# A change to a kernel

A Trainium2 kernel in raw Bass. Each change is traced through the code before it is run; then its result is given, and at the end why.

## The inputs

From the reference program:

~~~python
kernel_name = 'mk_macaron_d2_jaxref_r8_a78b52'
~~~

The reference program's inputs, by name, type and shape:

~~~text
L0_attn_x: float32 [16, 256, 128]
L0_attn_qkv_w: float32 [384, 128]
L0_attn_qkv_b: float32 [384]
L0_attn_out_w: float32 [128, 128]
L0_attn_out_b: float32 [128]
L0_ffn_wqkv: float32 [2, 128, 1536]
L0_ffn_q_scale: float32 [2, 64]
L0_ffn_k_scale: float32 [2, 64]
L0_ffn_wo: float32 [2, 512, 128]
L0_ffn_ln_g: float32 [2, 128]
L0_ffn_ln_b: float32 [2, 128]
L0_ffn_w1: float32 [2, 128, 682]
L0_ffn_b1: float32 [2, 682]
L0_ffn_w2: float32 [2, 341, 128]
L0_ffn_b2: float32 [2, 128]
L1_attn_qkv_weight: float32 [384, 128]
L1_attn_proj_weight: float32 [128, 128]
L1_attn_proj_bias: float32 [128]
L1_ffn_wr: float32 [128, 8]
L1_ffn_br: float32 [8]
L1_ffn_w1: float32 [8, 128, 512]
L1_ffn_b1: float32 [8, 512]
L1_ffn_w2: float32 [8, 512, 128]
L1_ffn_b2: float32 [8, 128]
~~~

## The kernel

This version passes the check below. Parts that the changes do not touch are left out, as marked.

~~~python
from contextlib import ExitStack
import numpy as np
import concourse.bass as bass
from concourse import mybir
F32 = mybir.dt.float32
I32 = mybir.dt.int32
F32R = mybir.dt.float32r
BF16 = mybir.dt.bfloat16
ALU = mybir.AluOpType
ACT = mybir.ActivationFunctionType
AX = mybir.AxisListType.X
SEQS, T, D = 16, 256, 128
LANES = 2
TILES = T // 128
P = 128
# ... lines 16 to 18 left out
HC = 3
DEPTH = 2
QK_SCALE = 8.0
ITEMS = DEPTH * SEQS
# ... lines 23 to 94 left out
    before = (p < f).astype(np.float32)
# ... lines 96 to 99 left out
    at, n = {}, 0
    for k, v in parts.items():
        at[k] = (n, n + v.shape[1])
        n += v.shape[1]
    return np.concatenate([v.astype(np.float32) for v in parts.values()], 1), at
def build(nc, io, at):
    ctx = ExitStack()
    with ctx:
        def sb(name, shape, dt=F32, on=ctx):
            return on.enter_context(nc.sbuf_tensor(name, shape, dt))
        def sem(name):
            return ctx.enter_context(nc.semaphore(name))
        lanes = range(LANES)
        PS = ctx.enter_context(nc.psum_tensor("psum", [P, 8, 512], F32))
        R = [PS[:, 4 * L:4 * L + 4, :] for L in lanes]
        X = sb("x_all", [P, SEQS, T])
        cen = [sb(f"centered{L}", [P, T]) for L in lanes]
        sqr = [sb(f"squared{L}", [P, T]) for L in lanes]
# ... lines 118 to 143 left out
        tab = sb("rot_tables", [P, DEPTH, 2, TILES, 2, DH])
# ... lines 145 to 154 left out
        lnb = sb("ln_b", [P, DEPTH])
        lng = sb("ln_g", [P, DEPTH])
        b1 = sb("b1", [P, DEPTH, 2 * HC])
        b2 = sb("b2", [P, DEPTH])
# ... lines 159 to 163 left out
        FW = 3 * INNER + 4 * P + 2 * HC * P + HC * P
# ... lines 165 to 173 left out
        scl = sqs[:, 0:8 * DH].rearrange("p (l g c d) -> p l g c d", l=DEPTH, g=2, c=2)
        with ExitStack() as ffn_small:
# ... lines 176 to 178 left out
            G = sb("gelu", [P, HC, T], F32, ffn_small)
            U = sb("gated", [P, HC, T], F32, ffn_small)
# ... lines 181 to 183 left out
        before = sb("rows_before", [P, P])
# ... lines 185 to 190 left out
        with ExitStack() as ffn_only:
            fw = sb("ffn_w", [P, DEPTH, FW - 3 * INNER], F32, ffn_only)
            qw_hi = sb("qkv_w_hi", [P, DEPTH, 3 * INNER], F32R, ffn_only)
            qw_lo = sb("qkv_w_lo", [P, DEPTH, 3 * INNER], F32R, ffn_only)
            Y = sb("y_all", [P, SEQS, T + 1], F32, ffn_only)
# ... lines 196 to 203 left out
        ycen, ocen = cen
# ... lines 205 to 223 left out
        mh = [work[1][:, 2048 + 512 * n:2560 + 512 * n] for n in range(3)]
        mq = [work[1][:, 3584 + 512 * n:4096 + 512 * n] for n in range(2)]
        yin = work[1][:, 0:TT * D].rearrange("p (t d) -> p t d", d=D)
        wbuf = [work[0][:, EW * n:EW * (n + 1)] for n in range(5)]
        xtile = [sb(f"tile_x{n}", [P, HX]) for n in range(XT)]
        xT = [sb(f"tile_xT{n}", [P, P]) for n in range(2)]
        gT = [sqs[:, 512 * n:512 * n + 512].rearrange("p (c t) -> p c t", c=EC) for n in range(3)]
        ysum = [work[1][:, 4608 + D * n:4608 + D * (n + 1)] for n in range(2)]
        yrow = [work[1][:, 4864 + D * n:4864 + D * (n + 1)] for n in range(4)]
        o1, o2, o3 = 0, 4 * P, 4 * P + 2 * HC * P
        xin = work[0][:, 0:4096].rearrange("p (n d) -> p n d", d=D)
        rest = [fw[:, l, :] for l in range(DEPTH)]
        raw_qkv = work[1][:, 6 * INNER:12 * INNER].rearrange("p (l n) -> p l n", l=2)
        lq = [work[n][:, 0:T] for n in range(2)] + [work[0][:, 6 * T:7 * T]]
        lcen = [cen[0][:, :], cen[1][:, :], work[1][:, 6 * T:7 * T]]
        lkv = [work[n][:, T:3 * T] for n in range(2)]
        lB = [work[n][:, 3 * T:4 * T] for n in range(2)]
        lden = [work[n][:, 4 * T:5 * T] for n in range(2)]
        lout = [work[n][:, 5 * T:6 * T] for n in range(2)]
        part = lambda name: stage[:, at[name][0]:at[name][1]]
        W2, B1, B2 = EF, EF + EC * P, EF + EC * P + EC
        bank = lambda n: R[n // 4][:, n % 4, :]
        x_done = sem("x_done")
        x_loaded, w_loaded, small_loaded, c_loaded = sem("x_loaded"), sem("w_loaded"), sem("small_loaded"), sem("c_loaded")
        ready, xT_ready, xT_sb = sem("ready"), sem("xT_ready"), sem("xT_sb")
        lbw, fold, chain = sem("lbw"), sem("fold"), sem("chain")
        f_y0, f_h, f_qk, f_cp, f_sq, f_cos, f_sin, f_sum, f_ss, f_ssm, f_rn, f_nrm = [sem(f"ffn_{n}") for n in
            ("y0", "h_split", "qk", "qk_sb", "sq", "cos", "sin", "rot", "ss", "ss_max", "rnorm", "qk_norm")]
        f_vsb, f_kT, f_qT, f_kb, f_qsb, f_s, f_smax, f_mlo, f_mT, f_mTs = [sem(f"ffn_{n}") for n in
# ... lines 253 to 260 stand in the diff
        lw_loaded, ew_loaded, id_ready, blank = sem("lw_loaded"), sem("ew_loaded"), sem("id_ready"), sem("blank_rows")
        m_mean, m_cen, m_sq, m_var, m_rstd, m_h = [sem(f"moe_{n}") for n in
            ("mean", "centered", "squared", "var", "rstd", "normed")]
        m_routed, m_score, m_rows, m_pick, m_rank, m_base, m_pos, m_tab = [sem(f"moe_{n}") for n in
            ("routed", "score", "rows", "pick", "rank", "base", "position", "tiles")]
        m_scat = [sem(f"moe_scattered{n}") for n in range(3)]
        m_xt, m_xT, m_up, m_g, m_down, m_y, m_yT = [sem(f"moe_{n}") for n in
            ("tile_t", "tile_T", "up", "gelu", "down", "y", "y_T")]
        m_xin = [sem(f"moe_tile_in{n}") for n in range(XT)]
        m_xrow = sem("moe_x_rows")
        m_yout = [sem(f"moe_y_out{n}") for n in range(4)]
        m_back = [sem(f"moe_back{n}") for n in range(BACK)]
        a_zero, a_mean, a_cen, a_sq, a_var, a_rstd, a_norm, a_h, a_qk, a_hi, a_split = [sem(f"attn_{n}") for n in
            ("zero", "mean", "centered", "squared", "var", "rstd", "normed", "h_split", "qk", "qk_hi", "qk_split")]
        a_v, a_vs, a_s, a_smax, a_m, a_mT, a_madd, a_st, a_p, a_o, a_oTs = [sem(f"attn_{n}") for n in
            ("v", "v_sb", "s", "s_max", "m_split", "mT", "m_added", "st", "p", "o", "oT_sb")]
        a_rows, a_on, a_oT, a_ocs, a_proj = [sem(f"attn_{n}") for n in
            ("o_rows", "o_norm", "o_cols", "o_cols_sb", "proj")]
        l_mean, l_cen, l_sq, l_var, l_rstd, l_norm, l_qkv, l_relu = [sem(f"lin_{n}") for n in
            ("mean", "centered", "squared", "var", "rstd", "normed", "qkv", "relu")]
        l_kv, l_mask, l_o, l_rec, l_on, l_proj = [sem(f"lin_{n}") for n in
            ("kv", "masked", "o", "rec", "o_norm", "proj")]
        def free(eng, done, n):
            if n > 0:
                eng.wait_ge(done, n)
        def halves():
            return ((slice(0, 64), slice(0, T)), (slice(64, P), slice(1, T + 1)))
        def rows_done(i):
            return i + 1 if i < PAIRS else PAIRS + 2 * (i - PAIRS + 1)
        def front_banks(i):
            return (0, 1, 4 + i % 2, 2 + i % 2) if i < PAIRS else (7, 7, 6, 1)
        def by_half(banks):
# ... lines 293 to 298 stand in the diff
            return io["consts"][:, at[name][0]:at[name][1]]
        block_ = ctx.enter_context(nc.Block())
        N_C = 5 + 12
        N_W = 6 + HEADS
        N_SMALL = 26
        N_EW = 2 * NE + 2
        h_area = [nc.dram_tensor(f"h_area{n}", (SLOTS, (HW, HX)[n]), F32).ap() for n in range(2)]
        out_rows = io["out"].rearrange("b t d -> (b t) d")
        y_tokens = nc.dram_tensor("y_tokens", (AREA + SLOTS, D), F32).ap()
        @block_.sync
        def _(sp):
            x_t = io["x"].rearrange("b (n p) d -> p (b n) d", p=P)
            for q in range(4):
                sp.dma_start(xin[:, 8 * q:8 * q + 8, :], x_t[:, 8 * q:8 * q + 8, :]).then_inc(x_loaded, 16)
            sp.wait_ge(ready, 4)
            for l in range(DEPTH):
                sp.dma_start(raw_qkv[:, l, :], io["wqkv"][l]).then_inc(w_loaded, 16)
                r = rest[l]
                for h in range(HEADS):
                    g, q = h // 4, h % 4
                    sp.dma_start(r[32 * q:32 * q + 32, 2 * g * P:(2 * g + 2) * P].rearrange("p (z n) -> p z n", z=2),
                                 io["wo"][l][h * DH:(h + 1) * DH, :].rearrange("(z p) n -> p z n", z=2)).then_inc(w_loaded, 16)
                for g in range(2):
                    a = o2 - o1 + g * HC * P
                    sp.dma_start(r[:, a:a + HID], io["w1"][l][:, g * HID:(g + 1) * HID]).then_inc(w_loaded, 16)
                for c in range(HC):
                    n = min(P, HID - c * P)
                    a = o3 - o1 + c * P
                    sp.dma_start(r[0:n, a:a + P], io["w2"][l][c * P:c * P + n, :]).then_inc(w_loaded, 16)
            sp.wait_ge(x_done, 1)
# ... lines 329 to 342 left out
            sp.wait_ge(x_done, SEQS * 3)
# ... lines 344 to 370 left out
        def load_small(eng):
            n = 0
            def load(dst, src):
                nonlocal n
                n += 1
                eng.dma_start(dst, src, allow_slow_non_contiguous=True).then_inc(small_loaded, 16)
            load(raw_qk[:, :], io["attn_w"][:, 0:8 * P])
            load(aw_vo[:, :], io["attn_w"][:, 8 * P:10 * P])
            for g, name in enumerate(("bias_q", "bias_k")):
# ... lines 380 to 387 left out
            load(b2[:, :], io["b2"].rearrange("l p -> p l"))
            for l in range(DEPTH):
                for g in range(2):
                    for c in range(HC):
                        m = min(P, HID - c * P)
                        load(b1[0:m, l, g * HC + c:g * HC + c + 1],
# ... lines 394 to 398 left out
        def _(pool):
            for l in range(DEPTH):
                pool.memset(rest[l], 0.0).then_inc(ready, 1)
# ... lines 402 to 411 left out
            pool.memset(ones64[:, :], 1.0).then_inc(ready, 1)
            pool.memset(Y[:, :, :], 0.0).then_inc(ready, 1)
            pool.iota(ids[:, :], [[P, TT]], base=0, channel_multiplier=1).then_inc(id_ready, 1)
            pool.iota(spare[:, :], [[P, SLOTS // P]], base=AREA, channel_multiplier=1).then_inc(id_ready, 1)
            def ffn(f):
                def sines(i, t):
                    l, _ = layer_of(i)
                    a = rA[:, t, :].rearrange("p (g h d) -> p g h d", g=2, h=HEADS)
                    b = rB[:, t, :].rearrange("p (g h d) -> p g h d", g=2, h=HEADS)
                    pool.wait_ge(f_cp, 2 * i + t + 1)
                    for h in range(2):
                        o_, i_ = slice(32 * h, 32 * h + 32), slice(32 - 32 * h, 64 - 32 * h)
                        last = pool.tensor_tensor(b[:, :, :, o_], a[:, :, :, i_],
                                                  tab[:, l, 1, t, :, o_].unsqueeze(2).to_broadcast([P, 2, HEADS, 32]),
                                                  ALU.mult)
                    last.then_inc(f_sin, 1)
                def rotated(i, t):
                    pool.wait_ge(f_sin, 2 * i + t + 1)
                    pool.wait_ge(f_cos, 2 * i + t + 1)
                    pool.tensor_tensor(rC[:, t, :], rC[:, t, :], rB[:, t, :], ALU.add).then_inc(f_sum, 1)
                def normed(s):
                    n = f * SEQS + s
                    free(pool, f_sum, 2 * (f * ITEMS + s - 1))
                    pool.wait_ge(o_rstd, n + 1)
                    for h, (r, c) in enumerate(halves()):
                        pool.tensor_tensor(Y[r, s, c], ocen[r, :], osq[r, :], ALU.mult).then_inc(f_y0, 1)
                        pool.wait_ge(f_y0, 2 * n + h + 1)
                def split_h(i):
                    l, s = layer_of(i)
# ... lines 441 to 458 stand in the diff
                        normed(k + 2)
            def attn():
                pool.wait_ge(x_done, SEQS)
                for n in range(3):
                    pool.memset(Vs[n], 0.0).then_inc(a_zero, 1)
                pool.memset(mpad, 0.0).then_inc(a_zero, 1)
                pool.wait_ge(a_zero, 4)
                for n in range(3):
                    pool.memset(Vs[n][:, :, :, ADH:ADH + 1], 1.0).then_inc(a_zero, 1)
                for n in range(SEQS):
                    pool.wait_ge(a_norm, n + 1)
                    free(pool, a_qk, 2 * (n - 1))
                    pool.tensor_copy(hh[n % 2][:, :], cen[n % 2][:, :]).then_inc(a_h, 1)
                    pool.wait_ge(a_h, 2 * n + 1)
                    pool.tensor_tensor(hl[n % 2][:, :], cen[n % 2][:, :], hh[n % 2][:, :].bitcast(F32), ALU.subtract)\
                        .then_inc(a_h, 1)
            ffn(0)
            attn()
            ffn(1)
            def moe(n):
                if n == 0:
                    pool.wait_ge(blank, 16 * 5 * (-(-(SLOTS // P) // 32)))
                for k in range(PAIRS):
                    i = n * PAIRS + k
                    pool.wait_ge(m_rows, rows_done(i))
                    pool.wait_ge(m_pos, i + 1)
                    for t in range(4):
                        o = 4 * k + t
                        pool.indirect_dma_start(out=h_area[n], in_=hrow[i % 3][:, t, 0:(HW, HX)[n]], in_offset=None,
# ... lines 488 to 503 left out
        def _(act):
            steps = [0]
            def link(ins):
                steps[0] += 1
                ins.then_inc(act_chain, 1)
                act.wait_ge(act_chain, steps[0])
            def ffn(f):
# ... lines 511 to 544 left out
                def square(i):
                    act.wait_ge(f_cen, i + 1)
                    act.activation(ysq[:, :], ycen[:, :], ACT.Square).then_inc(f_lsq, 1)
                def rstd(i):
                    act.wait_ge(f_var, i + 1)
                    link(act.activation(ysq[:, :], PS[:, 7, T:2 * T], ACT.Ln, bias=eps[:, 0:1]))
                    act.activation(ysq[:, :], ysq[:, :], ACT.Exp, scale=-0.5).then_inc(f_rstd, 1)
                def gelu(i):
                    l, _ = layer_of(i)
                    act.wait_ge(f_up, 2 * i + 1)
                    for c, b, o in ((0, 4, 0), (1, 4, T), (2, 0, 0)):
                        act.activation(G[:, c, :], PS[:, b, o:o + T], ACT.Gelu, bias=b1[:, l, HC + c:HC + c + 1])\
                            .then_inc(f_g, 1)
                    act.preload_act_table_set(LN_SET)
                def x_square(n):
                    act.wait_ge(o_cen, n + 1)
                    act.activation(osq[:, :], ocen[:, :], ACT.Square).then_inc(o_sq, 1)
# ... lines 562 to 566 left out
                for k in range(-2, ITEMS + 2):
                    i, n = f * ITEMS + k, f * SEQS + k + 2
                    new, mid, old, pre = 0 <= k < ITEMS, 0 <= k - 1 < ITEMS, 0 <= k - 2, k + 2 < SEQS
# ... lines 570 to 576 left out
                    if old:
                        square(i - 2)
                        rstd(i - 2)
# ... lines 580 to 583 left out
                    if old:
                        gelu(i - 2)
# ... lines 586 to 596 left out
            def attn():
# ... lines 598 to 600 left out
                def rstd(n):
# ... lines 602 to 620 left out
                for k in range(-2, SEQS + 4):
                    for p in range(8):
# ... lines 623 to 633 left out
                        if p == 5 and k + 2 < SEQS:
                            rstd(k + 2)
# ... lines 636 to 655 left out
            def moe(n):
                def gelu(i):
# ... lines 658 to 672 left out
                for j in range(ROWS):
                    gelu(n * ROWS + j)
            def lin():
# ... lines 676 to 678 left out
                def rstd(s):
# ... lines 680 to 693 left out
                for k in range(SEQS + 10):
# ... lines 695 to 706 left out
                    if 0 <= k - 1 < SEQS:
                        rstd(k - 1)
# ... lines 709 to 717 left out
            for l in range(DEPTH):
                for g, name in enumerate(("q_scale", "k_scale")):
# ... lines 720 to 732 left out
        def _(dve):
            steps = [0]
            def link(ins):
                steps[0] += 1
                ins.then_inc(chain, 1)
                dve.wait_ge(chain, steps[0])
# ... lines 739 to 749 left out
            for l in range(DEPTH):
                for g in range(2):
                    for c in range(2):
                        link(dve.tensor_tensor(
                            tab[:, l, c, :, g, :], rot[:, :, g, c, :],
                            scl[:, l, g, c, :].unsqueeze(1).to_broadcast([P, TILES, DH]), ALU.mult))
            for q in range(8):
                dve.wait_ge(xT_ready, q + 1)
                dve.tensor_copy(X[:, 2 * q:2 * q + 2, :].rearrange("p s t -> p (s t)"), R[q // 4][:, q % 4, :])\
                    .then_inc(xT_sb, 1)
            dve.wait_ge(small_loaded, 16 * N_SMALL)
            link(dve.tensor_copy(wr_eye[:, 0:NE], wr[:, :]))
            link(dve.tensor_copy(wr_eye[:, NE:NE + P], eye[:, :]))
            link(dve.tensor_scalar(raw_qk[:, 0:4 * P], raw_qk[:, 0:4 * P], float(ADH) ** -0.5, None, ALU.mult))
            link(split(aw_hi[:, :], aw_lo[:, :], raw_qk[:, :]))
            for g, (name, scale) in enumerate((("q", float(ADH) ** -0.5), ("k", 1.0))):
                link(dve.scalar_tensor_tensor(out=col_rows[:, g, :], in0=bias_rows[:, g, :], scalar=scale,
                                              in1=part(name + "_cols"), op0=ALU.mult, op1=ALU.add))
                link(dve.tensor_copy(qk_cols[:, g, :], col_rows[:, g, :]))
                link(dve.scalar_tensor_tensor(out=qk_cols[:, g, :], in0=qk_cols[:, g, :].bitcast(F32),
                                              scalar=part("lo_row")[:, g:g + 1], in1=col_rows[:, g, :], op0=ALU.mult,
                                              op1=ALU.add))
                link(dve.tensor_copy(qk_vals[:, g, :], part(name + "_vals")))
            dve.wait_ge(w_loaded, 16 * N_W * DEPTH)
            for l in range(DEPTH):
                dve.wait_ge(lbw, l + 1)
                link(dve.tensor_tensor(b1[:, l, :], b1[:, l, :], R[0][:, l, 0:2 * HC], ALU.add))
                link(split(qw_hi[:, l, :], qw_lo[:, l, :], raw_qkv[:, l, :]))
                w1r = rest[l][:, o2 - o1:o3 - o1]
# ... lines 779 to 785 stand in the diff
                def k_out(i):
                    dve.wait_ge(f_kT, i + 1)
                    link(dve.tensor_copy(in_halves(kT), by_half(PS[:, 5:7, :])))
                    dve.tensor_copy(kb[:, :, :], kT).then_inc(f_kb, 1)
                def o_norm(i, a):
                    dve.wait_ge(f_o, 2 * i + a + 1)
                    dve.wait_ge(f_rec, 2 * i + a + 1)
                    dve.tensor_tensor(OT[:, 2 * a:2 * a + 2, :], PS[:, (4, 2)[a], :].rearrange("p (z t) -> p z t", z=2),
                                      rec[:, a, :].unsqueeze(1).to_broadcast([P, 2, T]), ALU.mult).then_inc(f_on, 1)
                def cosines(i, t):
                    l, _ = layer_of(i)
                    g = lambda x: x.rearrange("p (g h d) -> p g h d", g=2, h=HEADS)
                    dve.wait_ge(f_cp, 2 * i + t + 1)
                    free(dve, f_qT, i)
                    dve.tensor_tensor(g(rC[:, t, :]), g(rA[:, t, :]),
                                      tab[:, l, 0, t, :, :].unsqueeze(2).to_broadcast([P, 2, HEADS, DH]), ALU.mult)\
                        .then_inc(f_cos, 1)
                def sums(i, t):
                    dve.wait_ge(f_sq, 2 * i + t + 1)
                    dve.tensor_reduce(sm[0][:, 16 * t:16 * t + 16], sq[:, t, :].rearrange("p (g d) -> p g d", d=DH), AX,
                                      ALU.add).then_inc(f_ss, 1)
                def clip(i):
                    dve.wait_ge(f_ss, 2 * i + 2)
                    dve.tensor_scalar(sm[0][:, 32:64], sm[0][:, 0:32], 1e-24, None, ALU.max).then_inc(f_ssm, 1)
                def qk_norm(i, t):
                    dve.wait_ge(f_rn, i + 1)
                    dve.wait_ge(f_sum, 2 * i + t + 1)
                    c_ = rC[:, t, :].rearrange("p (g d) -> p g d", d=DH)
                    dve.tensor_tensor(c_, c_, sm[0][:, 96 + 16 * t:112 + 16 * t].unsqueeze(2).to_broadcast([P, 16, DH]),
                                      ALU.mult).then_inc(f_nrm, 1)
# ... lines 816 to 831 left out
                    twice = lambda a: a.unsqueeze(2).to_broadcast([P, TILES, 2, HEADS])
                    mn = mneg[:, :, :].rearrange("p t (g r) -> p t g r", g=2)
                    link(dve.tensor_copy(mn[:, :, :, 0:HEADS], twice(mx)))
                    dve.tensor_tensor(mn[:, :, :, HEADS:2 * HEADS], twice(mx), mn[:, :, :, 0:HEADS], ALU.subtract)\
                        .then_inc(f_mlo, 1)
                def m_out(i):
                    dve.wait_ge(f_mT, i + 1)
                    dve.tensor_copy(mT[:, :], PS[:, 7, 0:T]).then_inc(f_mTs, 1)
                def resid(i):
                    _, s = layer_of(i)
                    dve.wait_ge(f_proj, i + 1)
                    for r, c in halves():
                        last = dve.tensor_tensor(Y[r, s, c], Y[r, s, c], PS[r, 7, 0:T], ALU.add)
                    last.then_inc(f_res, 1)
                def y_center(i):
                    _, s = layer_of(i)
                    dve.wait_ge(f_mean, i + 1)
                    dve.tensor_tensor(ycen[:, :], Y[:, s, 0:T], PS[:, 7, T:2 * T], ALU.subtract).then_inc(f_cen, 1)
                def y_normed(i):
                    dve.wait_ge(f_rstd, i + 1)
                    dve.tensor_tensor(ycen[:, :], ycen[:, :], ysq[:, :], ALU.mult).then_inc(f_norm, 1)
                def gated(i):
                    l, _ = layer_of(i)
                    dve.wait_ge(f_up, 2 * i + 2)
                    for c, b, o in ((0, 1, 0), (1, 1, T), (2, 0, T)):
                        dve.wait_ge(f_g, HC * i + c + 1)
                        last = dve.scalar_tensor_tensor(out=U[:, c, :], in0=PS[:, b, o:o + T], scalar=b1[:, l, c:c + 1],
                                                        in1=G[:, c, :], op0=ALU.add, op1=ALU.mult)
                    last.then_inc(f_u, 1)
# ... lines 861 to 876 stand in the diff
                    dve.tensor_tensor(ocen[:, :], X[:, n % SEQS, :], PS[:, 7, T:2 * T], ALU.subtract).then_inc(o_cen, 1)
                for k in range(-2, ITEMS + 2):
                    i, n = f * ITEMS + k, f * SEQS + k + 2
                    new, mid, old, pre = 0 <= k < ITEMS, 0 <= k - 1 < ITEMS, 0 <= k - 2, k + 2 < SEQS
                    if old:
                        o_norm(i - 2, 1)
                    if mid:
                        k_out(i - 1)
                    if old:
                        resid(i - 2)
                    if new:
                        cosines(i, 0)
                    if mid:
                        s_max(i - 1, 0)
                    if old:
                        y_center(i - 2)
                    if mid:
                        s_max(i - 1, 1)
                        s_max(i - 1, 2)
                        m_split(i - 1)
                    if old:
                        y_normed(i - 2)
                    if new:
                        sums(i, 0)
                    if mid:
                        m_out(i - 1)
                    if new:
                        cosines(i, 1)
                        sums(i, 1)
                        clip(i)
                    if old:
                        gated(i - 2)
# ... lines 909 to 912 left out
                    if old:
                        resid2(i - 2)
# ... lines 915 to 918 left out
            def attn():
                def center(n):
                    dve.wait_ge(a_mean, n + 1)
                    dve.tensor_tensor(cen[n % 2][:, :], X[:, n, :], PS[:, 7, 0:T], ALU.subtract).then_inc(a_cen, 1)
                def normed(n):
                    dve.wait_ge(a_rstd, n + 1)
                    dve.tensor_tensor(cen[n % 2][:, :], cen[n % 2][:, :], sqr[1][:, :], ALU.mult).then_inc(a_norm, 1)
                def low(n, g):
                    dve.wait_ge(a_hi, 2 * n + g + 1)
                    q_ = (qs, ks)[g][n % 3].rearrange("p (b c) t -> p b (c t)", b=2)
                    dve.scalar_tensor_tensor(out=q_, in0=q_.bitcast(F32), scalar=(lo_q, lo_k)[g][:, 0:1], in1=PS[:, 2:4, :],
                                             op0=ALU.mult, op1=ALU.add).then_inc(a_split, 1)
                def v_out(n):
                    dve.wait_ge(a_v, n + 1)
                    dve.tensor_tensor(Vs[n % 3][:, :, :, 0:ADH], PS[:, 7, 0:T].rearrange("p (t h d) -> p t h d", t=TILES, h=AH),
                                      bv[:, :].rearrange("p (h d) -> p h d", h=AH).unsqueeze(1)
                                      .to_broadcast([P, TILES, AH, ADH]), ALU.add).then_inc(a_vs, 1)
# ... lines 936 to 945 left out
                def m_add(k):
                    dve.wait_ge(a_mT, k + 1)
                    q_ = qs[k % 3].rearrange("p (b c) t -> p b (c t)", b=2)
                    dve.tensor_tensor(q_, q_.bitcast(F32), PS[:, 2:4, :], ALU.add).then_inc(a_madd, 1)
                def o_norm(n):
# ... lines 951 to 954 left out
                    dve.tensor_tensor(ocat.rearrange("p t (h d) -> p t h d", h=AH), o_[:, :, :, 0:ADH],
                                      rec_.unsqueeze(3).to_broadcast([P, TILES, AH, ADH]), ALU.mult).then_inc(a_on, 1)
                def x_out(n):
                    dve.wait_ge(a_proj, n + 1)
                    dve.scalar_tensor_tensor(out=X[:, n, :], in0=PS[:, 7, 0:T], scalar=ab[:, 0:1], in1=X[:, n, :],
                                             op0=ALU.add, op1=ALU.add).then_inc(x_done, 1)
                dve.wait_ge(a_zero, 7)
                for k in range(-2, SEQS + 4):
                    for p in range(8):
# ... lines 964 to 977 left out
                        if p == 5 and k + 2 < SEQS:
                            normed(k + 2)
# ... lines 980 to 983 left out
            def m_center(i):
                k = i % PAIRS
                dve.wait_ge(m_mean, i + 1)
                dve.tensor_tensor(mh[i % 3], X[:, 2 * k:2 * k + 2, :].rearrange("p s t -> p (s t)"),
                                  PS[:, front_banks(i)[0], :], ALU.subtract).then_inc(m_cen, 1)
            def m_normed(i):
                dve.wait_ge(m_rstd, i + 1)
                dve.tensor_tensor(mh[i % 3], mh[i % 3], mq[i % 2], ALU.mult).then_inc(m_h, 1)
            def m_picked(i):
# ... lines 993 to 997 left out
                link(dve.tensor_tensor(score[:, :, :], PS[:, b, 0:4 * NE].rearrange("p (t e) -> p t e", e=NE),
                                       br[:, :].unsqueeze(1).to_broadcast([P, 4, NE]), ALU.add))
                link(dve.tensor_reduce(top[:, :], score[:, :, :], AX, ALU.max))
                link(dve.tensor_tensor(pick[:, :, :], score[:, :, :], every(top), ALU.is_ge))
                link(dve.tensor_tensor(score[:, :, :], pick[:, :, :], order[:, :, :], ALU.mult))
                link(dve.tensor_reduce(top[:, :], score[:, :, :], AX, ALU.max))
                dve.tensor_tensor(pickb[i % 2][:, :, :], score[:, :, :], every(top), ALU.is_ge).then_inc(m_pick, 1)
            def m_position(i):
                k, b = i % PAIRS, front_banks(i)[3]
                dve.wait_ge(m_rank, i + 1)
                link(dve.tensor_tensor(rank[:, :, :], PS[:, b, 8 * NE:12 * NE].rearrange("p (t e) -> p t e", e=NE),
                                       base[:, :].unsqueeze(1).to_broadcast([P, 4, NE]), ALU.add))
                link(dve.tensor_tensor(rank[:, :, :], rank[:, :, :], pickb[i % 2][:, :, :], ALU.mult))
                link(dve.tensor_reduce(posf[:, :], rank[:, :, :], AX, ALU.add))
                dve.tensor_copy(pos[:, 4 * k:4 * k + 4], posf[:, :]).then_inc(m_pos, 1)
                dve.tensor_tensor(base[:, :], base[:, :], PS[:, b, 12 * NE:13 * NE], ALU.add).then_inc(m_base, 1)
                dve.wait_ge(m_base, i + 1)
            def moe(n):
                def tiles():
# ... lines 1017 to 1020 left out
                    link(dve.tensor_scalar(eint[:, :], num, float(P - 1), None, ALU.add))
                    link(dve.tensor_scalar(eint[:, :], eint[:, :], 7, None, ALU.arith_shift_right))
                    link(dve.tensor_copy(pad, eint[:, :]))
                    link(dve.tensor_tensor_scan(pend, pad, pad, 0.0, ALU.add, ALU.bypass))
                    link(dve.tensor_tensor(row_ge[:, :, :], row_no[:, :, :], every(pend), ALU.is_ge))
                    link(dve.tensor_reduce(rowf[:, 0, :], row_ge[:, :, :], AX, ALU.add))
                    dve.tensor_scalar(rowe[:, :], rowf[:, 0, :], float(NE - 1), None, ALU.min).then_inc(m_tab, 1)
                    link(dve.tensor_tensor(pbeg, pend, pad, ALU.subtract))
                    link(dve.scalar_tensor_tensor(out=at_, in0=pbeg, scalar=-float(P), in1=first[:, :], op0=ALU.mult,
                                                  op1=ALU.add))
                    link(dve.tensor_tensor(step[:, 0:NE - 1], at_[:, 1:NE], at_[:, 0:NE - 1], ALU.subtract))
                    link(dve.tensor_tensor(row_off[:, :, :], row_ge[:, :, :], every(step), ALU.mult))
                    link(dve.tensor_reduce(rowf[:, 1, :], row_off[:, :, :], AX, ALU.add))
                    dve.wait_ge(m_tab, 2 * n + 1)
                    dve.scalar_tensor_tensor(out=rows[:, :], in0=row_no[:, :, 0], scalar=float(P), in1=rowf[:, 1, :],
                                             op0=ALU.mult, op1=ALU.add).then_inc(m_tab, 1)
# ... lines 1037 to 1057 left out
                def y_out(i):
                    dve.wait_ge(m_down, i + 1)
                    free(dve, m_yout[i % 4], 16 * (i // 4))
                    if n == 0:
                        dve.tensor_tensor(yrow[i % 4][:, :], PS[:, 4 + i % 2, 0:P], wbuf[i % 5][:, B2:EW], ALU.add)\
                            .then_inc(m_y, 1)
                    else:
                        dve.wait_ge(m_y, i - 1)
                        link(dve.tensor_tensor(ysum[i % 2][:, :], PS[:, 4 + i % 2, 0:P], wbuf[i % 5][:, B2:EW], ALU.add))
                        dve.scalar_tensor_tensor(out=yrow[i % 4][:, :], in0=ysum[i % 2][:, :], scalar=0.5,
                                                 in1=xtile[i % XT][:, HW:HX], op0=ALU.mult, op1=ALU.add).then_inc(m_y, 1)
# ... lines 1069 to 1079 left out
                for s in range(SEQS if n == 0 else 0):
                    dve.wait_ge(m_yT, n * SEQS + s + 1)
                    dve.scalar_tensor_tensor(out=X[:, s, :], in0=bank(s % 4)[:, 0:T], scalar=0.5, in1=X[:, s, :],
                                             op0=ALU.mult, op1=ALU.add).then_inc(x_done, 1)
            def lin():
                def center(s):
                    dve.wait_ge(l_mean, s + 1)
                    free(dve, l_qkv, s - 2)
                    dve.tensor_tensor(lcen[s % 3], X[:, s, :], PS[:, 0, 0:T], ALU.subtract).then_inc(l_cen, 1)
                def normed(s):
                    dve.wait_ge(l_rstd, s + 1)
                    dve.tensor_tensor(lcen[s % 3], lcen[s % 3], sqr[s % 2][:, :], ALU.mult).then_inc(l_norm, 1)
                def masked(s):
                    dve.wait_ge(l_kv, s + 1)
                    free(dve, l_proj, s - 1)
                    dve.tensor_tensor(lB[s % 2][:, 0:P], PS[:, 4, 0:P], block[:, :], ALU.mult)
                    dve.tensor_scalar(lB[s % 2][:, P:2 * P], block[:, :], PS[:, 4, P:P + 1], None, ALU.mult)\
                        .then_inc(l_mask, 1)
                def o_norm(s):
                    dve.wait_ge(l_rec, s + 1)
                    dve.tensor_tensor(lout[s % 2], PS[:, 5, T:2 * T], lden[s % 2], ALU.mult).then_inc(l_on, 1)
                def x_out(s):
                    dve.wait_ge(l_proj, s + 1)
                    dve.scalar_tensor_tensor(out=X[:, s, :], in0=PS[:, 4, T:2 * T], scalar=lb_[:, 0:1], in1=X[:, s, :],
                                             op0=ALU.add, op1=ALU.add).then_inc(x_done, 1)
                link(dve.tensor_copy(base[:, :], first[:, :]))
                for k in range(SEQS + 10):
# ... lines 1107 to 1120 left out
                    if 0 <= k - 1 < SEQS:
                        normed(k - 1)
# ... lines 1123 to 1131 left out
            link(dve.tensor_scalar(first[:, :], order[:, 0, :], -float(AREA), float(NE * AREA), ALU.mult, ALU.add))
# ... lines 1133 to 1136 left out
        def _(pe):
# ... lines 1138 to 1144 left out
            pe.wait_ge(w_loaded, 16 * N_W * DEPTH)
            pe.wait_ge(small_loaded, 16 * N_SMALL)
            pe.wait_ge(xT_sb, 8)
            for l in range(DEPTH):
                for c in range(2 * HC):
                    a = o2 - o1 + c * P
                    last = pe.matmul(R[0][:, l, c:c + 1], rest[l][:, a:a + P], lnb[:, l:l + 1], start=True, stop=True)
                last.then_inc(lbw, 1)
            pe.wait_ge(fold, 1)
# ... lines 1154 to 1164 left out
            def bands(bs, n, w, m):
                for half in range(2):
                    for r, b in enumerate(bs):
# ... lines 1168 to 1171 left out
            def ffn(f):
# ... lines 1173 to 1183 left out
                def qk(i, t):
                    l, s = layer_of(i)
# ... lines 1186 to 1198 left out
                def v_proj(i):
                    l, s = layer_of(i)
# ... lines 1201 to 1206 left out
                def scores(i):
                    pe.wait_ge(f_kb, i + 1)
                    pe.wait_ge(f_qsb, i + 1)
                    pe.wait_ge(f_cp, min(2 * i + 3, 2 * ITEMS * (f + 1)))
                    groups = (((3, 6), range(8), P, 0, 0, ms0), ((4, 5), range(4), J0W, 1, WIN, ms1),
                              ((0, 1), range(4, 8), J0W, 1, WIN, ms1))
                    for bs, hs, w, _, _, m in groups:
                        bands(bs, len(hs) // 2, w, m)
                    for bs, hs, w, t, k0, _ in groups:
# ... lines 1216 to 1220 left out
                def m_T(i):
                    pe.wait_ge(f_mlo, i + 1)
                    free(pe, f_rstd, i)
                    pe.wait_ge(o_rstd, min(f * SEQS + i % ITEMS + 3, SEQS * (f + 1)))
# ... lines 1225 to 1228 left out
                def scores_T(i):
# ... lines 1230 to 1244 left out
                    pe.wait_ge(f_cp, min(2 * i + 4, 2 * ITEMS * (f + 1)))
                    masked(*groups[0])
                    pe.wait_ge(f_vsb, min(i + 2, ITEMS * (f + 1)))
                    masked(*groups[1])
                    pe.wait_ge(f_mTs, i + 1)
                    products(*groups[0])
                    products(*groups[1])
                    free(pe, f_u, i)
                    masked(*groups[2])
                    products(*groups[2])
                def attend(i, a):
                    if a == 0:
                        pe.wait_ge(f_p, 3 * i + 2)
                        free(pe, f_u, i)
                        pe.wait_ge(f_vsb, i + 1)
                    else:
                        pe.wait_ge(f_p, 3 * i + 3)
                    blocks = ((0, J0W, 0, 0), (P, T, 1, J0W))
                    for lo, hi, j, src in blocks:
                        for q in range(4):
                            last = pe.matmul(PS[32 * q:32 * q + 32, (3, 0)[a], lo:hi], ones64[:, 0:32],
                                             PT[:, 4 * a + q, src:src + hi - lo], start=j == 0, stop=j == 1,
                                             skip_group_check=True)
                    last.then_inc(f_den, 1)
                    for z in range(2):
                        for lo, hi, j, src in blocks:
                            for q in range(4):
                                d = (4 * a + q) * DH + 32 * z
                                last = pe.matmul(PS[32 * q:32 * q + 32, (4, 2)[a], z * T + lo:z * T + hi],
                                                 V[i % 2][:, j, d:d + 32], PT[:, 4 * a + q, src:src + hi - lo],
                                                 start=z == 0 and j == 0, stop=j == 1, skip_group_check=True)
                    last.then_inc(f_o, 1)
# ... lines 1277 to 1283 stand in the diff
                                         start=c == 0, stop=c == 3)
                    last.then_inc(f_proj, 1)
                def y_mean(i):
                    _, s = layer_of(i)
                    pe.wait_ge(f_res, i + 1)
                    pe.matmul(PS[:, 7, T:2 * T], ones[:, :], Y[:, s, 0:T], start=True, stop=True).then_inc(f_mean, 1)
                def y_var(i):
                    pe.wait_ge(f_lsq, i + 1)
                    pe.matmul(PS[:, 7, T:2 * T], ones[:, :], ysq[:, :], start=True, stop=True).then_inc(f_var, 1)
                def up(i):
                    l, _ = layer_of(i)
                    pe.wait_ge(f_norm, i + 1)
                    pe.wait_ge(f_smax, min(3 * i + 6, 3 * ITEMS * (f + 1)))
                    for n, (c, b, o) in enumerate(((3, 4, 0), (4, 4, T), (5, 0, 0), (2, 0, T), (0, 1, 0), (1, 1, T))):
                        last = pe.matmul(PS[:, b, o:o + T], fw[:, l, o2 + c * P:o2 + (c + 1) * P], ycen[:, :],
                                         start=True, stop=True)
                        if n in (3, 5):
                            last.then_inc(f_up, 1)
                def down(i):
                    l, _ = layer_of(i)
                    pe.wait_ge(f_u, i + 1)
                    pe.wait_ge(f_mTs, min(i + 2, ITEMS * (f + 1)))
                    pe.wait_ge(o_cen, min(f * SEQS + i % ITEMS + 5, SEQS * (f + 1)))
                    for c in range(HC):
                        last = pe.matmul(PS[:, 7, 0:T], fw[:, l, o3 + c * P:o3 + (c + 1) * P], U[:, c, :],
                                         start=c == 0, stop=c == HC - 1)
                    last.then_inc(f_down, 1)
                def x_mean(n):
                    free(pe, o_rstd, n)
                    free(pe, f_mTs, f * ITEMS + max(n % SEQS - 2, 0))
# ... lines 1314 to 1320 stand in the diff
                for k in range(-2, ITEMS + 2):
                    i, n = f * ITEMS + k, f * SEQS + k + 2
                    new, mid, old, pre = 0 <= k < ITEMS, 0 <= k - 1 < ITEMS, 0 <= k - 2, k + 2 < SEQS
                    if mid:
                        qk_T(i - 1)
                    if new:
                        qk(i, 0)
                    if old:
                        proj(i - 2)
                    if mid:
                        scores(i - 1)
                    if old:
                        y_mean(i - 2)
                    if new:
                        qk(i, 1)
                    if old:
                        y_var(i - 2)
                    if new:
                        v_proj(i)
                    if mid:
                        m_T(i - 1)
                    if old:
                        up(i - 2)
                    if pre:
                        x_mean(n)
                    if mid:
                        scores_T(i - 1)
                    if old:
                        down(i - 2)
# ... lines 1350 to 1355 left out
            def attn():
                def mean(n):
                    free(pe, a_vs, n - 1)
                    free(pe, a_rstd, n)
                    pe.matmul(PS[:, 7, 0:T], ones[:, :], X[:, n, :], start=True, stop=True).then_inc(a_mean, 1)
                def var(n):
# ... lines 1362 to 1376 left out
                def v_proj(k):
                    free(pe, x_done, SEQS + k - 2 if k > 2 else 0)
# ... lines 1379 to 1459 left out
                pe.wait_ge(x_done, SEQS)
                for k in range(-2, SEQS + 4):
                    for p in range(8):
# ... lines 1463 to 1472 left out
                        if p == 2 and k + 2 < SEQS:
                            mean(k + 2)
                        if p in (2, 4) and 0 <= k + 1 < SEQS:
                            qk(k + 1, p // 2 - 1)
                        if p == 4 and k + 2 < SEQS:
                            var(k + 2)
# ... lines 1479 to 1482 left out
            def m_mean_(i):
                k = i % PAIRS
                pe.wait_ge(x_done, SEQS * 3 if i < PAIRS else SEQS * 4 + 2 * k + 2)
# ... lines 1486 to 1489 left out
                pe.matmul(PS[:, front_banks(i)[0], :], ones[:, :], X[:, 2 * k:2 * k + 2, :].rearrange("p s t -> p (s t)"),
# ... lines 1491 to 1495 left out
            def m_router(i):
                _, _, b, c = front_banks(i)
# ... lines 1498 to 1506 left out
            def m_x_rows(i):
                pe.wait_ge(m_rows, rows_done(i) - 1)
                for t in range(4):
                    last = pe.transpose(PS[:, front_banks(i)[2], t * P:(t + 1) * P],
                                        X[:, 2 * (i % PAIRS) + t // 2, (t % 2) * P:(t % 2 + 1) * P], eye[:, :])
# ... lines 1512 to 1525 left out
            def moe(n):
# ... lines 1527 to 1530 left out
                def up(i):
# ... lines 1532 to 1537 left out
                def down(i):
# ... lines 1539 to 1554 left out
                for k in range(ROWS + 3):
# ... lines 1556 to 1558 left out
                    if k >= 3:
                        down(i - 3)
                    if 0 <= k - 1 < ROWS:
                        up(i - 1)
                for s in range(SEQS if n == 0 else 0):
                    i = n * SEQS + s
                    pe.wait_ge(m_back[s * BACK // SEQS], 16 * (n + 1))
                    if s >= 4:
                        pe.wait_ge(x_done, SEQS * (3 + 2 * n) + s - 3)
# ... lines 1568 to 1570 left out
            def lin():
                wq, wkv, wp = 0, P, 3 * P
                def mean(s):
                    free(pe, l_cen, s)
                    free(pe, l_rstd, s - 1)
                    pe.matmul(PS[:, 0, 0:T], ones[:, :], X[:, s, :], start=True, stop=True).then_inc(l_mean, 1)
                def var(s):
# ... lines 1578 to 1587 left out
                def kv(s):
                    pe.wait_ge(l_relu, s + 1)
                    free(pe, l_mask, s)
                    free(pe, x_done, SEQS * 4 + s - 2 if s > 2 else 0)
# ... lines 1592 to 1602 left out
                def proj(s):
                    pe.wait_ge(l_on, s + 1)
                    free(pe, x_done, SEQS * 4 + s)
                    pe.matmul(PS[:, 4, T:2 * T], lw[:, wp:wp + P], lout[s % 2], start=True, stop=True).then_inc(l_proj, 1)
                pe.wait_ge(x_done, SEQS * 4)
                for k in range(SEQS + 9):
# ... lines 1609 to 1612 left out
                    if k < SEQS:
                        mean(k)
                    if 0 <= k - 4 < SEQS:
                        out(k - 4)
                    if 0 <= k - 1 < SEQS:
                        var(k - 1)
# ... lines 1619 to 1636 left out
def kernel(**inputs):
# ... lines 1638 to 1640 left out
    consts, at = shape_constants()
# ... lines 1642 to 1651 left out
    arrays = dict(
# ... lines 1653 to 1657 left out
        b2=f["L0_ffn_b2"], wr=f["L1_ffn_wr"], br=f["L1_ffn_br"], ew1=f["L1_ffn_w1"], eb1=f["L1_ffn_b1"],
# ... lines 1659 to 1666 left out
~~~

## The check

Each version is built for the chip and then run in the instruction-level simulator with its race detector on. The run must end, and the outputs must be finite and agree with the reference within bounds. A version can fail by a data race, a semaphore race, a deadlock, NaN or inf, wrong values, a read of memory that it has not written, or a refusal by the build. The simulator fills memory that was never written with NaN and refuses most reads of bytes that still belong to an earlier tile.

## Change 1, to the kernel above

~~~diff
--- before.py
+++ after.py
@@ -253,8 +253,8 @@
             ("v_sb", "kT", "qT", "k_bf", "qT_sb", "s", "s_max", "m_lo", "mT", "mT_sb")]
         f_st, f_p, f_den, f_o, f_rec, f_on, f_proj, f_res = [sem(f"ffn_{n}") for n in
             ("st", "p", "den", "o", "rec", "o_norm", "proj", "resid")]
-        f_mean, f_cen, f_lsq, f_var, f_rstd, f_norm, f_up, f_g, f_u, f_down, f_res2 = [sem(f"ffn_{n}") for n in
-            ("mean", "centered", "squared", "var", "rstd", "normed", "up", "gelu", "gated", "down", "resid2")]
+        f_mean, f_cen, f_lsq, f_var, f_rstd, f_norm, f_up, f_g, f_u, f_down, f_res2, f_half = [sem(f"ffn_{n}") for n in
+            ("mean", "centered", "squared", "var", "rstd", "normed", "up", "gelu", "gated", "down", "resid2", "half_resid")]
         o_mean, o_cen, o_sq, o_var, o_rstd = [sem(f"pre_{n}") for n in
             ("mean", "centered", "squared", "var", "rstd")]
         act_chain = sem("act_chain")
@@ -293,6 +293,12 @@
             return banks.rearrange("p b (n x) -> p b n x", x=64)
         def in_halves(a):
             return a.rearrange("p c (t b x) -> p b (c t) x", t=TILES, b=2)
+        def items_done(eng, i):
+            f, k = (i - 1) // ITEMS, (i - 1) % ITEMS
+            if i > 0 and k < SEQS:
+                eng.wait_ge(f_res2, f * SEQS + k + 1)
+            elif i > 0:
+                eng.wait_ge(x_done, 2 * SEQS * f + k - SEQS + 1)
         def layer_of(i):
             return i % ITEMS // SEQS, i % SEQS
         def const(name):
@@ -441,18 +447,29 @@
                     if l == 0:
                         pool.wait_ge(f_y0, 2 * (f * SEQS + s + 1))
                     else:
-                        pool.wait_ge(f_res2, i - SEQS + 1)
+                        items_done(pool, i - SEQS + 1)
                     free(pool, f_qk, 3 * (i - 1))
                     pool.tensor_copy(hh[i % 2][:, :], Y[:, s, 0:T]).then_inc(f_h, 1)
                     pool.wait_ge(f_h, 2 * i + 1)
                     pool.tensor_tensor(hl[i % 2][:, :], Y[:, s, 0:T], hh[i % 2][:, :].bitcast(F32), ALU.subtract)\
                         .then_inc(f_h, 1)
-                for k in range(-2, ITEMS):
+                def half_resid(i):
+                    _, s = layer_of(i)
+                    pool.wait_ge(f_res, i + 1)
+                    for r, c in halves():
+                        last = pool.tensor_scalar(ocen[r, :], Y[r, s, c], 0.5, None, ALU.mult)
+                    last.then_inc(f_half, 1)
+                    pool.wait_ge(f_half, 2 * (f * SEQS + s) + 1)
+                    pool.tensor_tensor(X[:, s, :], X[:, s, :], ocen[:, :], ALU.add).then_inc(f_half, 1)
+                    pool.wait_ge(f_half, 2 * (f * SEQS + s) + 2)
+                for k in range(-2, ITEMS + 2):
                     i = f * ITEMS + k
                     for t in range(TILES):
-                        if k >= 0:
+                        if 0 <= k < ITEMS:
                             sines(i, t)
                             rotated(i, t)
+                        if t == 0 and k - 2 >= SEQS:
+                            half_resid(i - 2)
                     if 0 <= k + 1 < ITEMS:
                         split_h(i + 1)
                     if k + 2 < SEQS:
@@ -779,7 +796,10 @@
                 last = dve.tensor_scalar(w1r, w1r, lng[:, l:l + 1], None, ALU.mult)
                 if l < DEPTH - 1:
                     link(last)
-            last.then_inc(fold, 1)
+            link(last)
+            w2r = rest[DEPTH - 1][:, o3 - o1:o3 - o1 + HC * P]
+            link(dve.tensor_scalar(w2r, w2r, 0.5, None, ALU.mult))
+            dve.tensor_scalar(b2[:, DEPTH - 1:DEPTH], b2[:, DEPTH - 1:DEPTH], 0.5, None, ALU.mult).then_inc(fold, 1)
             dve.wait_ge(fold, 1)
             dve.wait_ge(ready, 11)
             def ffn(f):
@@ -861,16 +881,15 @@
                 def resid2(i):
                     l, s = layer_of(i)
                     dve.wait_ge(f_down, i + 1)
-                    for r, c in halves():
-                        last = dve.scalar_tensor_tensor(out=Y[r, s, c], in0=PS[r, 7, 0:T], scalar=b2[r, l:l + 1],
-                                                        in1=Y[r, s, c], op0=ALU.add, op1=ALU.add)
-                    last.then_inc(f_res2, 1)
-                    if l == DEPTH - 1:
-                        dve.wait_ge(f_res2, i + 1)
+                    if l < DEPTH - 1:
                         for r, c in halves():
-                            last = dve.scalar_tensor_tensor(out=X[r, s, :], in0=Y[r, s, c], scalar=0.5, in1=X[r, s, :],
-                                                            op0=ALU.mult, op1=ALU.add)
-                        last.then_inc(x_done, 1)
+                            last = dve.scalar_tensor_tensor(out=Y[r, s, c], in0=PS[r, 7, 0:T], scalar=b2[r, l:l + 1],
+                                                            in1=Y[r, s, c], op0=ALU.add, op1=ALU.add)
+                        last.then_inc(f_res2, 1)
+                    else:
+                        dve.wait_ge(f_half, 2 * (f * SEQS + s + 1))
+                        dve.scalar_tensor_tensor(out=X[:, s, :], in0=PS[:, 7, 0:T], scalar=b2[:, l:l + 1],
+                                                 in1=X[:, s, :], op0=ALU.add, op1=ALU.add).then_inc(x_done, 1)
                 def x_center(n):
                     dve.wait_ge(o_mean, n + 1)
                     free(dve, f_y0, 2 * n)
@@ -1277,7 +1296,7 @@
                 def proj(i):
                     l, _ = layer_of(i)
                     pe.wait_ge(f_on, 2 * i + 2)
-                    free(pe, f_res2, i)
+                    items_done(pe, i)
                     pe.wait_ge(o_rstd, min(f * SEQS + i % ITEMS + 4, SEQS * (f + 1)))
                     for c in range(4):
                         last = pe.matmul(PS[:, 7, 0:T], fw[:, l, o1 + c * P:o1 + (c + 1) * P], OT[:, c, :],
@@ -1314,7 +1333,7 @@
                     pe.matmul(PS[:, 7, T:2 * T], ones[:, :], X[:, n % SEQS, :], start=True, stop=True).then_inc(o_mean, 1)
                 def x_var(n):
                     pe.wait_ge(o_sq, n + 1)
-                    free(pe, f_res2, f * ITEMS + max(n % SEQS - 3, 0))
+                    items_done(pe, f * ITEMS + max(n % SEQS - 3, 0))
                     pe.matmul(PS[:, 7, T:2 * T], ones[:, :], osq[:, :], start=True, stop=True).then_inc(o_var, 1)
                 pe.wait_ge(ready, 11)
                 free(pe, x_done, SEQS * 2 * f)
~~~

### Trace

1. Hunks in diff order.
- H1: new semaphore `f_half`.
- H2: helper `items_done(eng, i)` waits on `f_res2` (layer 0 items) or `x_done` (layer 1 items).
- H3, Pool: `split_h` uses `items_done`; new `half_resid` writes `ocen`, reads `Y[r, s, c]`, updates `X[:, s, :]`, counts on `f_half`; loop runs to `ITEMS + 2`.
- H4, DVE setup: `w2r` and `b2[:, 1:2]` scaled by 0.5; `fold` moves to the last of these.
- H5, DVE `resid2`: `f_res2` only for layer 0; layer 1 waits `f_half`, reads bank 7 columns 0:T, writes `X`, increments `x_done`.
- H6, H7, PE: `proj` and `x_var` use `items_done`.

2. Counts. SEQS = 16, ITEMS = 32. `f_res2` now gains 16 per pass, `f_half` 32, `x_done` 16 as before. Does `items_done` name the right completion?
- i = 1: f = 0, k = 0, `f_res2` ≥ 1, resid2(0).
- i = 16: k = 15, `f_res2` ≥ 16.
- i = 17: k = 16, `x_done` ≥ 1, resid2(16).
- i = 32: k = 31, `x_done` ≥ 16.
- i = 33: f = 1, k = 0, `f_res2` ≥ 17.
- i = 49: k = 16, `x_done` ≥ 33; attn's `x_out` supplies 17 to 32.
- i = 63: k = 30, `x_done` ≥ 47.

Each value is that of resid2(i − 1). `split_h(16)` calls `items_done(pool, 1)`, `split_h(48)` calls it with 33, needing 17. `x_var` passes f·32 + 0..12; for f = 1, s ≤ 3 it is 32, `x_done` ≥ 16, already met. Any further waiters on `f_res2` would be in lines left out.

3. `half_resid` schedule: k − 2 ≥ 16 gives k = 18..33, items 16..31, s = 0..15. Own waits for f = 0: s = 0 waits 1 then 2, s = 15 waits 31 then 32; f = 1, s = 0 waits 33 then 34. DVE waits `2 * (f * SEQS + s + 1)`: 2, 32, 34. All match. Pool is the only incrementer and waits between increments, so each value has one source. `sines`, `split_h` and `normed` keep guards that hold for k = 32, 33.

4. Arithmetic. Old: Y₂ = PS + b2 + Y, X += 0.5·Y₂. New: X += 0.5·Y on Pool, then X = (PS' + b2') + X with PS' from halved w2 and b2' halved. The sums agree. `rest[l]` is `fw[:, l, :]`; `w2r` spans `o3 - o1 : o3 - o1 + HC*P`, the range the loads fill, while `down` reads `fw[:, l, o3 + c*P ...]`. With `o1, o2, o3 = 0, 4*P, 4*P + 2*HC*P`, o1 = 0 and both are columns 1280:1664. Rows beyond `n` hold zeros from `pool.memset(rest[l], 0.0)`. The halving runs once and serves both passes. The column shift of `halves()` lands in unshifted `ocen[r, :]`, as the old write into `X[r, s, :]` did. Layer 1's Y₂ is no longer stored; `normed(s)` of the next pass rewrites `Y[r, s, c]`.

5. H4 ordering. DVE has passed `small_loaded` (b2) and `w_loaded` (w2). `link(last)` and `link(...w2r...)` are awaited in turn, so `fold` = 1 implies all three writes. PE has `pe.wait_ge(fold, 1)` before `ffn`; DVE has `dve.wait_ge(fold, 1)` before reading `b2`. PE's `lbw` matmuls read columns 512:1280 only. Closed.

6. Operand legality. Pool touches SBUF only (`ocen`, `Y`, `X`), fp32, both halves with equal input and output partitions. The DVE op has one PSUM tensor input, with `b2` and `X` from partition 0. Legal.

7. Is `ocen` (`cen[1]`) free at k = 18? Its ffn users: `x_center` writes, `x_square` reads, Pool `normed` reads. The last, `normed(15)`, runs at k = 13 after `o_rstd` ≥ n + 1, which follows the square, and ends with `pool.wait_ge(f_y0, 2*n + h + 1)`. `pre` is false from k = 14. Between consecutive calls, the closing wait on `f_half` completes the add before the next `tensor_scalar` overwrites `ocen`. The add waits on the increment of the second half only. The Trainium skill, "GPSIMD Engine Reference", says a Pool instruction completes when all eight cores are done, and each core starts the next instruction after its share of the last; partitions 0:64 belong to cores 0–3 in both instructions, so no core reads another's bytes. Afterwards attn's `center(1)` writes `cen[1]` behind `a_mean`, from PE after `pe.wait_ge(x_done, SEQS)`, which follows `f_half` ≥ 32. For f = 1, `x_center(16)` follows `free(pe, x_done, SEQS*2*f)`. Ordered.

8. Pool's read of `Y[r, s, c]`: writer `resid(i)`, awaited through `f_res` ≥ i + 1. No later DVE write to that `Y` remains in layer 1; `y_mean` and `y_center` only read. The next writer is Pool's `normed`, after the `f_half` waits.

9. Pool's write of `X[:, s, :]`: earlier accesses are the initial copy (or attn's `x_out`), PE `x_mean(n)` and DVE `x_center(n)`. They precede `o_cen`, `o_sq`, `o_var`, `o_rstd` ≥ n + 1, which Pool awaited in `normed(s)`. DVE's later read and write follow `dve.wait_ge(f_half, 2*(f*SEQS + s + 1))`. Readers after that wait on `x_done`, incremented by that same instruction.

10. Bank 7. The layer 1 read of `PS[:, 7, 0:T]` now carries `x_done`, not `f_res2`. The next PE write in the printed order is `proj(i + 1)`, which waits `items_done(pe, i + 1)`, the value of resid2(i) by step 2. `y_mean`, `y_var` and `m_T` come later on PE, behind that wait. `x_var` does not run for k ≥ 14. Lines 1350 to 1355 of the PE loop are left out. After the loop attn's `mean` waits on `x_done` ≥ 16.

11. Deadlock? At k = 18 Pool runs `sines(18,0)`, `rotated(18,0)`, then `half_resid(16)` needing `f_res` ≥ 17. DVE order: `resid(16)`, then `cosines(18,0)`; `rotated` already awaited `f_cos`, so `resid(16)` is issued ahead and needs nothing further from Pool. DVE's `resid2(16)` sits late in k = 18 and waits on Pool only for `half_resid(16)`, earlier on Pool than `sines(18,1)`. At k = 32: `resid(30)` needs `proj(30)`, needing `x_done` ≥ 14 from resid2(29) at k = 31, fed by `half_resid(29)` at Pool's k = 31. k = 33 repeats this with 31 and 15. The chain only points backwards.

12. Removed block: `dve.wait_ge(f_res2, i + 1)` guarded a same-engine read of `Y` that no longer exists. Formerly `proj(i)` in layer 1 waited on the first of two steps; it now waits on the single one.

13. Weighing. Counts, values, operands and buffer reuse all close on printed lines. The riskiest new access is Pool's update of `X[:, s, :]` through borrowed `ocen`, closed by `dve.wait_ge(f_half, 2 * (f * SEQS + s + 1))` and by the `f_y0` wait ending `normed`. The residual doubt is the half-0 write of `ocen`, covered only by the second instruction's increment. The version is expected to pass.

Verdict before the run: it passes the check (chance of passing: 80 in 100).

### Result

The version failed with a data race.

~~~text
RaceCondition: Serialization hazard (Pool instruction with Q7 core 4 reading SBUF partitions 64-79 then Pool instruction with Q7 core 0 reading SBUF partitions 64-79): the earlier instruction is Pool instruction #225 and engine Pool is only synchronized with Pool instructions through #224 when the current instruction issues; two Q7 cores both reading, or both writing, the same 16 SBUF partitions at the same time can corrupt data and hang the Pool engine (seen on trn2 hardware). Make the Pool engine wait for the earlier instruction's completion before it issues the current one.
Earlier instruction:
I-1788 :  PL TensorTensor wait:S[ffn_cos]>=37 out=[dt.float32@work0_set+4096:[[6144, 128], [1, 1024]]] in=[dt.float32@work0_set+4096:[[6144, 128], [1, 1024]], dt.float32@work0_set+2048:[[6144, 128], [1, 1024]]] op=AluOpType.add  update:S[ffn_rot]++1
Current instruction:
I-1791 :  PL TensorScalarPtr out=[dt.float32@centered1_set+16384:[[256, 64], [1, 256]]] in=[dt.float32@y_all_set+263169:[[4112, 64], [1, 256]], 0.5] op0=AluOpType.mult reverse0=False op1=AluOpType.bypass reverse1=False apply_transpose=False is_tensor_scalar_addr=False is_scalar_tensor_tensor=False is_tensor_tensor_scan=False negate_second_output=False  update:S[ffn_half_resid]++1
~~~

## Trying a fix

The message pairs the earlier I-1788, the `rC` add of `rotated(18, 0)` (it waits `ffn_cos` >= 37), with the current I-1791, the second `tensor_scalar` of `half_resid(16)`. I-1788 covers 128 partitions, so core 4 serves 64-79. I-1791 starts at partition 64 and cores are counted from there, so core 0 serves 64-79. Pool is synchronized only through #224, while I-1788 is #225. `half_resid` waits on `f_res`, which says nothing of that add, and issues both halves of `for r, c in halves():` with no wait between them. A repair must complete earlier Pool work before the half at 64. Counting and awaiting each half, as `normed` does with `f_y0`, supplies this wherever the call stands; `f_half` then gains three per item, so the DVE wait follows.

~~~diff
--- before.py
+++ after.py
@@ -457,10 +457,9 @@
                     _, s = layer_of(i)
                     pool.wait_ge(f_res, i + 1)
-                    for r, c in halves():
-                        last = pool.tensor_scalar(ocen[r, :], Y[r, s, c], 0.5, None, ALU.mult)
-                    last.then_inc(f_half, 1)
-                    pool.wait_ge(f_half, 2 * (f * SEQS + s) + 1)
+                    for h, (r, c) in enumerate(halves()):
+                        pool.tensor_scalar(ocen[r, :], Y[r, s, c], 0.5, None, ALU.mult).then_inc(f_half, 1)
+                        pool.wait_ge(f_half, 3 * (f * SEQS + s) + h + 1)
                     pool.tensor_tensor(X[:, s, :], X[:, s, :], ocen[:, :], ALU.add).then_inc(f_half, 1)
-                    pool.wait_ge(f_half, 2 * (f * SEQS + s) + 2)
+                    pool.wait_ge(f_half, 3 * (f * SEQS + s) + 3)
                 for k in range(-2, ITEMS + 2):
                     i = f * ITEMS + k
@@ -888,5 +887,5 @@
                         last.then_inc(f_res2, 1)
                     else:
-                        dve.wait_ge(f_half, 2 * (f * SEQS + s + 1))
+                        dve.wait_ge(f_half, 3 * (f * SEQS + s + 1))
                         dve.scalar_tensor_tensor(out=X[:, s, :], in0=PS[:, 7, 0:T], scalar=b2[:, l:l + 1],
                                                  in1=X[:, s, :], op0=ALU.add, op1=ALU.add).then_inc(x_done, 1)
~~~

The half at partition 0 uses the same cores as a full instruction, and its awaited completion also covers the `rC` add before the half at 64 issues. The second wait separates that half from the full add into `X`. Counts close: item s = 0 gives 1, 2, 3, and the last item of a pass gives 48, the value DVE awaits; pass 1 begins at 49. No cyclic wait is added. The remaining risk is a second fault in left-out lines that the early stop hid. Chance of passing: 85 in 100.

The patched version passed the check.

The run confirms that awaiting each half cures the fault with no separate wait on `f_sum`; the patched version was not run on a chip. Pool now completes the first half before it issues the second, while the change keeps its purpose. The forecast's "the last item of a pass gives 48" holds for pass 0 alone: pass 1 ends at 96. No other printed place needs mending.

## Why change 1 failed

The rule is the message's: two Q7 cores both reading, or both writing, the same 16 partitions at the same time are a hazard though the buffers differ. The Trainium skill, "GPSIMD Engine Reference", agrees that consecutive Pool instructions are no barrier between cores. Before the change the printed split by `halves()` on Pool was `normed`, protected by `free(pool, f_sum, ...)` and `f_y0`. The message reports corruption and hangs on trn2; the check runs in the simulator only.

The trace in hindsight. Step 7 stopped short: "partitions 0:64 belong to cores 0–3 in both instructions, so no core reads another's bytes". That holds for the first half and the add, but the step looked at those two only and never asked which cores serve `slice(64, P)`. Step 8 checked `Y[r, s, c]` for data dependences only. Step 11 wrote out the order `sines(18,0)`, `rotated(18,0)`, `half_resid(16)` but tested it for deadlock alone; `rotated` ends in `.then_inc(f_sum, 1)` with no Pool wait behind it.

The printed `normed` was the signal: the same `halves()` loop on Pool opens with `free(pool, f_sum, ...)`, although its `Y` and `ocen` are not buffers of `rotated`, and waits after each half. `half_resid` had neither; the patched version passes with the wait after each half alone. The semaphore counts and column ranges of steps 2 to 5 recount correctly. Step 13 was wrong to call Pool's update of `X[:, s, :]` the riskiest new access and to expect a pass. Its doubt about the first half's write of `ocen` is not what the message reports; the patched version removes it with the same wait.

To carry over. When a change adds a Pool compute instruction whose start partition differs from that of Pool instructions near it, as here 64 beside 0, count the cores from each start. Where two different cores both read, or both write, the same 16 partitions, check that Pool waits for the earlier compute instruction, or for a Pool compute instruction issued after it, to complete before it issues the later one, even where they share no buffer. Compare its waits with those of an existing Pool loop of the same partition split.
